# A change to a kernel

A Trainium2 kernel in raw Bass. Each change is traced through the code before it is run; then its result is given, and at the end why.

## The inputs

From the reference program:

~~~python
kernel_name = 'mk_prb_d2_jaxref_r8_c255a3'
~~~

The reference program's inputs, by name, type and shape:

~~~text
L0_attn_hidden_states: float32 [2, 1024, 256]
L0_attn_Wq: float32 [256, 256]
L0_attn_Wk: float32 [256, 256]
L0_attn_Wv: float32 [256, 256]
L0_attn_Wo: float32 [256, 256]
L0_attn_bank_weights: float32 [16, 4]
L0_attn_memories: float32 [4, 16, 16, 16]
L0_attn_memory_norms: float32 [4, 16, 16]
L0_ffn_w_gating: float32 [2, 256, 1024]
L0_ffn_w_linear: float32 [1024, 256]
L1_attn_wq: float32 [256, 3072]
L1_attn_wkv_a: float32 [256, 128]
L1_attn_wkv_b: float32 [64, 4096]
L1_attn_wo: float32 [2048, 256]
L1_attn_kv_norm_w: float32 [64]
L1_ffn_W_router: float32 [256, 8]
L1_ffn_W_gate: float32 [256, 688]
L1_ffn_W_up: float32 [256, 688]
L1_ffn_W_down: float32 [688, 256]
L1_ffn_sA_gate: float32 [256, 8]
L1_ffn_sB_gate: float32 [8, 688]
L1_ffn_sA_up: float32 [256, 8]
L1_ffn_sB_up: float32 [8, 688]
L1_ffn_sA_down: float32 [688, 8]
L1_ffn_sB_down: float32 [8, 256]
L1_ffn_A_gate: float32 [8, 256, 8]
L1_ffn_B_gate: float32 [8, 8, 688]
L1_ffn_A_up: float32 [8, 256, 8]
L1_ffn_B_up: float32 [8, 8, 688]
L1_ffn_A_down: float32 [8, 688, 8]
L1_ffn_B_down: float32 [8, 8, 256]
L1_ffn_expert_bias: float32 [8]
~~~

## The kernel

This version passes the check below. Parts that the changes do not touch are left out, as marked.

~~~python
import concourse.bass as bass
from concourse import mybir
from contextlib import ExitStack
B, T, D = 2, 1024, 256
H0, D0, NB = 16, 16, 4
HID = 1024
H, NOPE, ROPE, VD, KVR = 16, 128, 64, 128, 64
E, RANK, DFF = 8, 8, 688
CH = 512
NC = T // CH
TPC = CH // 128
KD = D // 128
FM = [(m * 128, min(128, DFF - m * 128)) for m in range((DFF + 127) // 128)]
NM = len(FM)
SCALE = (NOPE + ROPE) ** -0.5
LN_EPS, MEM_EPS, RMS_EPS = 1e-5, 1e-6, 1e-6
MASKED = -1e30
RING = 4
ROWS_SLOT = (1, 5)
LAG = 3
GELU_C, GELU_S = 0.044677734375, 0.796875
C_ID, C_MASK, C_SEL = 0, 128, 256
C_TRI = C_SEL + 8 * 128
C_BLK = C_TRI + 64
C_COS = C_BLK + 64
C_SIN = C_COS + 8 * 64
C_END = C_SIN + 8 * 64
def fused_two_layers(nc, x_in, const_in, wq0_in, wo0_in, mem_in, mnorm_in, mrow_in, bw_in, bwself_in,
                     wg_in, wl_in, wqT_in, wkT_in, wqr_in, wvT_in, wo_in, wkva_in, kvw_in,
                     ra_in, wgu_in, wd_in, lora_in, bgu_in, ad_in, bd_in, ebias_in, out):
    fp32, bf16, fp8 = mybir.dt.float32, mybir.dt.bfloat16, mybir.dt.float8e4
    ALU, ACT, AX = mybir.AluOpType, mybir.ActivationFunctionType, mybir.AxisListType
    ctx = ExitStack()
    with ctx:
        def sb(name, shape, dt=fp32):
            return ctx.enter_context(nc.sbuf_tensor(name, shape, dt))
        def sem(name):
            return ctx.enter_context(nc.semaphore(name))
        xg = sb("xg", [128, NC, TPC, D])
        const = sb("const", [128, C_END])
        ident = const[:, C_ID:C_ID + 128]
        sel = const[:, C_SEL:C_TRI].rearrange("p (j c) -> p j c", j=8)
        tri = const[:, C_TRI:C_BLK].rearrange("p (e f) -> p e f", e=E)
        blk = const[:, C_BLK:C_COS]
        cos = const[:, C_COS:C_SIN].rearrange("p (t r) -> p t r", t=8)
        sin = const[:, C_SIN:C_END].rearrange("p (t r) -> p t r", t=8)
        identb = sb("identb", [128, 128], bf16)
        maskb = sb("maskb", [128, 128], bf16)
        selb = sb("selb", [128, 8, 128], bf16)
        wq0 = sb("wq0", [128, KD, D])
        wo0 = sb("wo0", [128, KD, D])
# ... lines 52 to 60 left out
        WQH = sb("WQH", [128, KD, H, 128], bf16)
        WQL = sb("WQL", [128, KD, H, 128], bf16)
        GH = sb("GH", [128, H // 2, D], bf16)
        GL = sb("GL", [128, H // 2, D], bf16)
        KVH = sb("KVH", [128, KD, 128], bf16)
        KVL = sb("KVL", [128, KD, 128], bf16)
        kvw = sb("kvw", [128, KVR])
        ra = sb("ra", [128, KD, 136])
        GUH = sb("GUH", [128, KD, 2, DFF], bf16)
        GUL = sb("GUL", [128, KD, 2, DFF], bf16)
        WDH = sb("WDH", [128, NM, D], bf16)
        WDL = sb("WDL", [128, NM, D], bf16)
        BGH = sb("BGH", [128, DFF], bf16)
        BGL = sb("BGL", [128, DFF], bf16)
        ADH = sb("ADH", [128, NM, 64], bf16)
        ADL = sb("ADL", [128, NM, 64], bf16)
        BDH = sb("BDH", [64, D], bf16)
        BDL = sb("BDL", [64, D], bf16)
        ebias = sb("ebias", [128, E])
        KTH = sb("KTH", [128, T], bf16)
        KTL = sb("KTL", [128, T], bf16)
        LAT = sb("LAT", [128, T // 128, 130], bf16)
        XH = sb("XH", [128, KD, CH], bf16)
        XL = sb("XL", [128, KD, CH], bf16)
# ... lines 85 to 94 left out
        maxT = sb("maxT", [2 * TPC, 128], bf16)
        tilesel = sb("tilesel", [2 * TPC, TPC, 128], bf16)
        ARENA = 25700
        arena = sb("arena", [128, ARENA])
        class Cut:
            def __init__(self):
                self.at = 0
            def take(self, words, dt=fp32):
                a = arena[:, self.at:self.at + words]
                self.at += words
                assert self.at <= ARENA, self.at
                return a if dt == fp32 else a.bitcast(dt)
# ... lines 107 to 109 left out
        r_wkT = cut.take(H * 64).rearrange("p (h d) -> p h d", h=H)
        r_wqr = cut.take(KD * H * 64).rearrange("p (k h d) -> p k h d", k=KD, h=H)
        r_wvT = cut.take(H * 64).rearrange("p (h d) -> p h d", h=H)
        r_wo = cut.take(H * D).rearrange("p (h d) -> p h d", h=H)
# ... lines 114 to 122 left out
        QTH = cut.take(H * CH // 2, bf16).rearrange("p (h n) -> p h n", h=H)
        QTL = cut.take(H * CH // 2, bf16).rearrange("p (h n) -> p h n", h=H)
        P = cut.take(RING * CH).rearrange("p (b n) -> p b n", b=RING)
# ... lines 126 to 128 left out
        PH = cut.take(RING * CH // 2, bf16).rearrange("p (b n) -> p b n", b=RING)
        PL = cut.take(RING * CH // 2, bf16).rearrange("p (b n) -> p b n", b=RING)
# ... lines 131 to 160 left out
        ZH = cut.take(CH // 2, bf16)
        ZL = cut.take(CH // 2, bf16)
# ... lines 163 to 168 left out
        knr = cut.take(TPC)
        tt = cut.take(2 * CH).rearrange("p (b n) -> p b n", b=2)
        a1 = cut.take(2 * CH).rearrange("p (b n) -> p b n", b=2)
        hf = cut.take(2 * CH).rearrange("p (b n) -> p b n", b=2)
        HH = cut.take(NM * CH // 2, bf16).rearrange("p (m n) -> p m n", m=NM)
        HL = cut.take(NM * CH // 2, bf16).rearrange("p (m n) -> p m n", m=NM)
        zw = cut.take(TPC * 64).rearrange("p (t c) -> p t c", t=TPC)
        Z2H = cut.take(CH // 2, bf16)
        Z2L = cut.take(CH // 2, bf16)
        assert cut.at <= l0_low
        ps = ctx.enter_context(nc.psum_tensor("ps", [128, 8, 512], fp32))
        def token_major(bank, t):
            return ps[:, bank + t // 2, (t % 2) * 256:(t % 2) * 256 + D]
        def token_major_all(bank):
            return ps[:, bank:bank + 2, :].rearrange("p b (t d) -> p (b t) d", t=2)
        loads = ["const", "small", "l0", "wg", "wl", "wq", "wv", "kva", "gu", "wd", "tail"]
        ld = {n: sem("loaded_" + n) for n in loads}
        x_loaded = [sem(f"x_loaded{c}") for c in range(NC)]
        sums_ready = sem("sums_ready")
        prep_mm = sem("prep_mm")
        prep_hi = sem("prep_hi")
        prep_lo = sem("prep_lo")
        prep_dve = sem("prep_dve")
        prep_act = sem("prep_act")
        prep_sum = sem("prep_sum")
        prep_done = sem("prep_done")
        half_set = sem("half_set")
        link = sem("dve_link")
        names = """var_ready rstd_ready xn_ready xT_ready xnT_ready xq8_ready xsplit_ready q_ready e_ready sig_ready
        gu_ready gate_copied up_copied sq_ready inner_ready tanh_ready act8_ready norm_ready r_ready rbc_ready sn_ready comb_done
        combT_ready y0_ready y1_ready y1_added fb_ready ra_ready th_ready kvc_ready kvs_ready kss_ready knr_ready ktok_ready
# ... lines 200 to 205 left out
        S = {n: sem(n) for n in names}
        stored = sem("stored")
        block = ctx.enter_context(nc.Block())
        def output_bank(n, t):
            return (0, 1, 4, 5)[t] if n == B * NC - 1 else t % 2
        def query_step(i):
            return i // TPC, i % TPC
        def first_unit(i, units):
            return [i - 7] if 0 <= i - 7 < units else []
        def row(c):
            return slice(c * CH, (c + 1) * CH)
        @block.sync
        def _(sp):
            def load(dst, src, name):
                sp.dma_start(dst, src).then_inc(ld[name], 16)
            def x_rows(b, c):
                return x_in[b, row(c), :].rearrange("(t p) d -> p t d", p=128)
            def out_rows(b, c):
                return out[b, row(c), :].rearrange("(t p) d -> p t d", p=128)
            load(r_wvT, wvT_in, "wv")
            load(const[:, :], const_in, "const")
            load(bw[:, :], bw_in, "small")
            load(r_wkT, wkT_in, "wq")
            sp.dma_start(xg[:, 0], x_rows(0, 0)).then_inc(x_loaded[0], 16)
            load(r_kva, wkva_in.rearrange("(k p) n -> p k n", p=128), "kva")
            load(ebias[:, :], ebias_in.partition_broadcast(128), "kva")
            load(r_bgu, bgu_in, "tail")
            load(r_ad[0:FM[-1][1], NM - 1, :], ad_in[(NM - 1) * 128:DFF, :], "tail")
            load(r_gu.rearrange("p k g n -> p k (g n)"), wgu_in.rearrange("(k p) g n -> p k (g n)", p=128), "gu")
            load(r_wd[:, 0:NM - 1, :], wd_in[0:(NM - 1) * 128, :].rearrange("(m p) n -> p m n", p=128), "wd")
            load(wq0[:, :, :], wq0_in.rearrange("(k p) n -> p k n", p=128), "l0")
            load(mem[:, :, :], mem_in, "l0")
            load(r_wg.rearrange("p k g n -> p k (g n)"), wg_in.rearrange("(k p) g n -> p k (g n)", p=128), "wg")
            sp.dma_start(xg[:, 1], x_rows(0, 1)).then_inc(x_loaded[1], 16)
            for b in range(B):
                for c in range(NC):
                    sp.wait_ge(S["out_added"], (b * NC + c + 1) * TPC)
                    sp.dma_start(out_rows(b, c), xg[:, c]).then_inc(stored, 16)
                    if b + 1 < B:
                        sp.wait_ge(stored, 16 * (b * NC + c + 1))
                        sp.dma_start(xg[:, c], x_rows(b + 1, c)).then_inc(x_loaded[c], 16)
            sp.wait_ge(stored, 16 * B * NC)
        @block.gpsimd
        def _(pool):
# ... lines 250 to 252 left out
            def row_scales(n, l):
                for g in range(2):
                    ts = slice(2 * g, 2 * g + 2)
                    pool.wait_ge(S["var_ready"], (n * 2 + l) * 2 + g + 1)
                    nc.gpsimd.tensor_tensor(rstd[:, ts], ve[:, ts], nhalf[:, ts], ALU.pow) \
                        .then_inc(S["rstd_ready"], 1)
            row_scales(0, 0)
            for n in range(B * NC):
# ... lines 261 to 264 left out
                for i in range(16):
                    u, (q, t) = n * 16 + i, query_step(i)
                    cs = cos[:, TPC * c + t, :].unsqueeze(1).broadcast_to([128, 4, 64])
                    if i >= 2:
                        pool.wait_ge(S["qr_ready"], u - 1)
# ... lines 270 to 272 left out
                NJ = TPC * (c + 1)
                def jn(h, j):
                    return b * (16 * 12) + c * 64 + h * NJ + j
# ... lines 276 to 289 left out
                def context(h, par, g, pairs=None):
                    i = (n * H + h) * 2 + g
                    ts = slice(2 * g, 2 * g + 2)
                    pool.wait_ge(S["cv_ready"], i + 1)
                    nc.gpsimd.tensor_tensor(csum[:, ts], cv[:, ts, 0:64], cv[:, ts, 64:128], ALU.add) \
                        .then_inc(S["csum_ready"], 1)
                    if pairs is not None:
# ... lines 297 to 299 left out
                    nc.gpsimd.tensor_tensor(ctok[:, ts, 64 * par:64 * par + 64], csum[:, ts],
                                            linv[:, ts].unsqueeze(2).broadcast_to([128, 2, 64]), ALU.mult) \
                        .then_inc(S["ctok_ready"], 1)
                def step(h, par, pairs=None):
                    context(h - 1, 1 - par, 0, pairs)
                    if c:
                        context(h - 1, 1 - par, 1)
                        split_max(h + 1, 1 - par)
                    else:
                        split_max(h + 1, 1 - par)
                        context(h - 1, 1 - par, 1)
# ... lines 311 to 320 left out
                    for g in range(2):
                        context(h, h % 2, g, pairs if g == 0 else None)
        BANKS = [("g", i) for i in range(H // 4)] + [("wq", i) for i in range(4)] \
            + [("gu", i) for i in range(4)] + [("wd", i) for i in range(NM // 2)]
        SUMS = H // 4 + 4
        def bank_of(i):
            return 2 * (i % 4)
        @block.scalar
        def _(act):
            def load(dst, src, name):
                act.dma_start(dst, src).then_inc(ld[name], 16)
            load(r_wo, wo_in.rearrange("(h p) n -> p h n", p=128), "wv")
            load(mrow[:, :], mrow_in, "small")
            load(bwself[:, :], bwself_in, "small")
            load(r_wqT, wqT_in, "wq")
            load(r_wqr.rearrange("p k h n -> p k (h n)"), wqr_in.rearrange("(k p) h n -> p k (h n)", p=128), "wq")
            load(kvw[:, :], kvw_in.partition_broadcast(128), "kva")
            load(ra[:, :, :], ra_in.rearrange("(k p) n -> p k n", p=128), "kva")
            load(r_ad[:, 0:NM - 1, :], ad_in[0:(NM - 1) * 128, :].rearrange("(m p) n -> p m n", p=128), "tail")
            load(r_bd[0:64, :], bd_in, "tail")
            load(r_lora[0:72, :], lora_in, "gu")
            load(r_wd[0:FM[-1][1], NM - 1, :], wd_in[(NM - 1) * 128:DFF, :], "wd")
            load(wo0[:, :, :], wo0_in.rearrange("(k p) n -> p k n", p=128), "l0")
            load(mnorm[:, :, :], mnorm_in, "l0")
            load(r_wl, wl_in.rearrange("(k p) n -> p k n", p=128), "wl")
            for i, (kind, j) in enumerate(BANKS):
                src = ps[:, bank_of(i)]
                if i == H // 4:
                    act.wait_ge(prep_dve, 2)
                    nc.scalar.activation(bsm[:, 4:8], bw[:, :], ACT.Exp, bias=bsm[:, 0:1]).then_inc(prep_act, 1)
                    nc.scalar.activation(bsm[:, 8:9], bwself[:, :], ACT.Exp, bias=bsm[:, 0:1]).then_inc(prep_act, 1)
                    act.wait_ge(ld["wq"], 48)
                    for k in range(KD):
                        nc.scalar.activation(WQH[:, k, :, 64:128], r_wqr[:, k], ACT.Copy, scale=SCALE) \
                            .then_inc(prep_act, 1)
                if kind == "wq":
                    act.wait_ge(prep_mm, i + 1)
                    k, hh = j // 2, j % 2
                    nc.scalar.activation(WQH[:, k, 8 * hh:8 * hh + 8, 0:64],
                                         src.rearrange("p (h d) -> p h d", h=8), ACT.Copy, scale=SCALE) \
                        .then_inc(prep_hi, 1)
                elif kind == "g":
                    act.wait_ge(prep_mm, i + 1)
                    nc.scalar.copy(GH[:, 2 * j:2 * j + 2, :], src.rearrange("p (h d) -> p h d", h=2)) \
                        .then_inc(prep_hi, 1)
                elif kind == "gu":
                    act.wait_ge(prep_sum, i + 1 - SUMS)
                    k, g = j // 2, j % 2
# ... lines 369 to 383 left out
                def copies(q):
                    i = n * 4 + q
                    act.wait_ge(S["gu_ready"], i + 1)
                    nc.scalar.copy(gcp[:, q], ps[:, 2:4, :]).then_inc(S["gate_copied"], 1)
                    nc.scalar.copy(ucp[:, q], ps[:, 4:6, :]).then_inc(S["up_copied"], 1)
                    act.wait_ge(S["gate_copied"], i + 1)
                    if q >= 2:
                        act.wait_ge(S["tanh_ready"], i - 1)
                    nc.scalar.activation(inner[:, q % 2], gcp[:, q], ACT.Square).then_inc(S["sq_ready"], 1)
                def tanh(q):
                    i = n * 4 + q
                    act.wait_ge(S["inner_ready"], i + 1)
                    if q >= 2:
                        act.wait_ge(S["act8_ready"], i - 1)
                    nc.scalar.activation(tanhg[:, q % 2], inner[:, q % 2], ACT.Tanh).then_inc(S["tanh_ready"], 1)
# ... lines 399 to 412 left out
            def layer1(n):
# ... lines 414 to 423 left out
                def gate_tanh(m):
                    i, w = n * NM + m, FM[m][1]
                    act.wait_ge(S["m_ready"], i + 1)
                    if m >= 2:
                        act.wait_ge(S["hf_ready"], i - 1)
                    nc.scalar.activation(tt[0:w, m % 2], ps[0:w, 2 + 2 * (m % 2), :], ACT.Tanh, scale=0.5) \
                        .then_inc(S["tt_ready"], 1)
                def hidden_high(m):
                    w = FM[m][1]
                    act.wait_ge(S["hf_ready"], n * NM + m + 1)
                    nc.scalar.copy(HH[0:w, m], hf[0:w, m % 2]).then_inc(S["hh_ready"], 1)
# ... lines 435 to 445 left out
                def copy_queries(i):
                    u = n * 16 + i
                    act.wait_ge(S["qp_ready"], u + 1)
                    if i >= 4:
                        act.wait_ge(S["qt_ready"], u - 3)
                    nc.scalar.copy(qtok[:, i % 4], ps[:, i % 2, :].rearrange("p (h c) -> p h c", h=4)) \
                        .then_inc(S["qn_ready"], 1)
                def q_high(i):
                    u, (q, t) = n * 16 + i, query_step(i)
                    act.wait_ge(S["qt_ready"], u + 1)
                    nc.scalar.copy(QTH[:, 4 * q:4 * q + 4, t * 128:t * 128 + 128],
                                   ps[:, 2 + i % 2, :].rearrange("p (h c) -> p h c", h=4)) \
                        .then_inc(S["qth_ready"], 1)
# ... lines 459 to 463 left out
                NJ = TPC * (c + 1)
                def jn(h, j):
                    return b * (16 * 12) + c * 64 + h * NJ + j
                def exps(h, j):
                    w0 = max(0, j - TPC * c) * 128
                    i, p = jn(h, j), j % RING
                    act.wait_ge(S["st_ready"], i + 1)
                    if not (isinstance(h, int) and h == 0 and j < RING):
                        act.wait_ge(S["pv_done"], i - RING + 1)
                    nc.scalar.activation(P[:, p, w0:CH], ps[:, 4 + j % 2, w0:CH], ACT.Exp)
                    nc.scalar.activation(PH[:, p, w0:CH], ps[:, 4 + j % 2, w0:CH], ACT.Exp) \
                        .then_inc(S["ph_ready"], 1)
                def copy_context(h, g):
                    act.wait_ge(S["pv_done"], jn(h, TPC * c + 2 * g + 1) + 1)
                    if not (isinstance(h, int) and h == 0):
                        act.wait_ge(S["ctok_ready"], (n * H + h - 1) * 2 + g + 1)
                    nc.scalar.copy(cv[:, 2 * g:2 * g + 2, 0:129],
                                   ps[:, 6 + g, :].rearrange("p (t c) -> p t c", t=2)[:, :, 0:129]) \
                        .then_inc(S["cv_ready"], 1)
                def context_high(pair):
                    act.wait_ge(S["ct_ready"], n * (H // 2) + pair + 1)
                    nc.scalar.copy(QTH[:, pair, :] if isinstance(pair, int) else
                                   QTH[:, bass.ds(pair, 1), :].rearrange("p a n -> p (a n)"),
                                   ps[:, 3, :]).then_inc(S["cth_ready"], 1)
                def step(h, pair=None, first=False):
                    for j in range(NJ):
                        if j in (0, 2) and not first:
                            copy_context(h - 1, j // 2)
                        if pair is not None and j == 1:
                            context_high(pair)
                        exps(h, j)
# ... lines 495 to 502 left out
                copy_context(H - 1, 1)
                context_high(H // 2 - 1)
            layer0(0)
            for n in range(B * NC):
                layer1(n)
                if n + 1 < B * NC:
                    layer0(n + 1)
        @block.vector
        def _(dve):
            v = nc.vector
            count = [0]
            def own(ins):
                count[0] += 1
                ins.then_inc(prep_dve, 1)
                dve.wait_ge(prep_dve, count[0])
            dve.wait_ge(ld["const"], 16)
            v.tensor_copy(identb[:, :], ident)
            v.tensor_copy(selb[:, :, :], sel)
            v.tensor_tensor(tilesel[:, :, :], const[0:8, C_ID:C_ID + 4].unsqueeze(2).broadcast_to([8, TPC, 128]),
                            const[0:8, C_ID + 4:C_ID + 8].unsqueeze(2).broadcast_to([8, TPC, 128]), ALU.add)
            v.memset(LAT[:, :, 128:130], 1.0)
            v.tensor_copy(maskb[:, :], const[:, C_MASK:C_MASK + 128])
            k_link = [0]
            def linked(ins):
                k_link[0] += 1
                ins.then_inc(link, 1)
                dve.wait_ge(link, k_link[0])
            def row_stats(n, l, before=None):
                c = n % NC
                halves = [range(2 * g, 2 * g + 2) for g in range(2)]
                for g, ts in enumerate(halves):
                    if before:
                        before(g)
                    for t in ts:
                        ins = v.bn_stats(stats[:, t, :], xg[:, c, t, :])
                    if g:
                        linked(ins)
                for ts in halves:
                    for t in ts:
                        ins = v.bn_aggr(mv[:, t, :], stats[:, t, :])
                linked(ins)
                for g in range(2):
                    s = slice(2 * g, 2 * g + 2)
                    v.tensor_scalar(ve[:, s], mv[:, s, 1], LN_EPS, None, ALU.add).then_inc(S["var_ready"], 1)
            def normalise_rows(n, l):
                i, c = 2 * n + l, n % NC
                for g in range(2):
                    dve.wait_ge(S["rstd_ready"], 2 * i + g + 1)
                    for t in (2 * g, 2 * g + 1):
                        ins = v.tensor_scalar(xn[:, t, :], xg[:, c, t, :], mv[:, t, 0:1], rstd[:, t:t + 1],
                                              ALU.subtract, ALU.mult)
                    ins.then_inc(S["xn_ready"], 1)
            def add_adapter(i):
                kind, j = BANKS[i]
                dve.wait_ge(prep_mm, i + 1)
                if kind == "gu":
                    k, g = j // 2, j % 2
                    two = ps[:, bank_of(i):bank_of(i) + 2, :].rearrange("p b n -> p (b n)")[:, 0:DFF]
                    ins = v.scalar_tensor_tensor(r_gu[:, k, g, :], two, 1.0 / RANK, r_gu[:, k, g, :],
                                                 ALU.mult, ALU.add)
                else:
                    for a in range(2):
                        m = 2 * j + a
                        w = FM[m][1]
                        ins = v.scalar_tensor_tensor(r_wd[0:w, m, :], ps[0:w, bank_of(i), a * D:a * D + D],
                                                     1.0 / RANK, r_wd[0:w, m, :], ALU.mult, ALU.add)
                ins.then_inc(prep_sum, 1)
            for i, (kind, j) in enumerate(BANKS):
                src = ps[:, bank_of(i)]
                if i == H // 4:
                    dve.wait_ge(ld["small"], 48)
                    own(v.tensor_reduce(bsm[:, 0:1], bw[:, :], AX.X, ALU.max, negate=True))
                    own(v.tensor_reduce(bsm[:, 1:2], mrow[:, :], AX.X, ALU.add))
                    dve.wait_ge(prep_act, 2)
                    own(v.tensor_reduce(bsm[:, 2:3], bsm[:, 4:8], AX.X, ALU.add))
                    own(v.reciprocal(bsm[:, 3:4], bsm[:, 2:3]))
                    own(v.tensor_tensor(bsm[:, 9:10], bsm[:, 8:9], bsm[:, 3:4], ALU.mult))
                    dve.wait_ge(x_loaded[0], 16)
                    row_stats(0, 0)
                    dve.wait_ge(sums_ready, 1)
                    own(v.tensor_scalar(bankw[0:64, :], ps[0:64, 7, 0:1], MEM_EPS, bsm[:, 9:10], ALU.is_ge, ALU.mult))
                    v.tensor_copy(bankw[64:128, :], bankw[0:64, :])
                    dve.wait_ge(prep_act, 4)
                    for k in range(KD):
                        v.scalar_tensor_tensor(WQL[:, k, :, 64:128], r_wqr[:, k], SCALE, WQH[:, k, :, 64:128],
                                               ALU.mult, ALU.subtract)
                if i == H // 4 + 4:
                    dve.wait_ge(ld["kva"], 64)
                    dve.wait_ge(ld["tail"], 64)
                    w = FM[-1][1]
                    v.tensor_copy(KVH[:, :, :], r_kva)
                    v.tensor_copy(BGH[:, :], r_bgu)
                    v.tensor_copy(ADH[:, 0:NM - 1, :], r_ad[:, 0:NM - 1, :])
                    v.tensor_copy(ADH[0:w, NM - 1, :], r_ad[0:w, NM - 1, :])
                    own(v.tensor_copy(BDH[:, :], r_bd[0:64, :]))
                    v.tensor_tensor(KVL[:, :, :], r_kva, KVH[:, :, :], ALU.subtract)
                    v.tensor_tensor(BGL[:, :], r_bgu, BGH[:, :], ALU.subtract)
                    v.tensor_tensor(ADL[:, 0:NM - 1, :], r_ad[:, 0:NM - 1, :], ADH[:, 0:NM - 1, :], ALU.subtract)
                    v.tensor_tensor(ADL[0:w, NM - 1, :], r_ad[0:w, NM - 1, :], ADH[0:w, NM - 1, :], ALU.subtract)
                    own(v.tensor_tensor(BDL[:, :], r_bd[0:64, :], BDH[:, :], ALU.subtract))
                if kind == "gu" and j == 0:
                    add_adapter(i)
                if kind in ("gu", "wd") and i + 1 < len(BANKS):
                    add_adapter(i + 1)
                if kind == "wq":
                    k, hh = j // 2, j % 2
                    dve.wait_ge(prep_hi, i + 1)
# ... lines 610 to 613 left out
                elif kind == "g":
                    dve.wait_ge(prep_hi, i + 1)
                    v.tensor_tensor(GL[:, 2 * j:2 * j + 2, :], src.rearrange("p (h d) -> p h d", h=2),
                                    GH[:, 2 * j:2 * j + 2, :], ALU.subtract).then_inc(prep_lo, 1)
                elif kind == "gu":
                    k, g = j // 2, j % 2
                    dve.wait_ge(prep_hi, i + 1)
# ... lines 621 to 630 left out
            def add_output(n, t):
                dve.wait_ge(S["o_ready"], n * TPC + t + 1)
                v.tensor_tensor(xg[:, n % NC, t], xg[:, n % NC, t], ps[:, output_bank(n, t), 0:D],
                                ALU.add) \
                    .then_inc(S["out_added"], 1)
            def layer0(n, prev):
                def output(t):
                    if prev is not None:
                        add_output(prev, t)
                c = n % NC
                if prev is None:
                    normalise_rows(n, 0)
                    dve.wait_ge(ld["wg"], 16)
                    v.tensor_copy(wg8[:, :, :, :], r_wg, saturate=True)
                dve.wait_ge(S["xnT_ready"], 2 * n + 1)
                v.tensor_copy(xq8, xnT, saturate=True).then_inc(S["xq8_ready"], 1)
                if prev is None:
                    dve.wait_ge(ld["wl"], 16)
                    v.tensor_copy(wl8[:, :, :], r_wl, saturate=True)
                for g in range(KD):
                    dve.wait_ge(S["e_ready"], KD * n + g + 1)
                    linked(v.tensor_scalar(ex[:, g], ex[:, g], 1.0, None, ALU.min))
                    ins = v.scalar_tensor_tensor(sig[:, g], ps[:, 6 + g, :], 1.0, ex[:, g], ALU.add, ALU.max)
                ins.then_inc(S["sig_ready"], 1)
                def gelu_inner(q):
                    dve.wait_ge(S["sq_ready"], n * 4 + q + 1)
                    t = inner[:, q % 2]
                    linked(v.tensor_tensor(t, t, gcp[:, q], ALU.mult))
                    linked(v.tensor_scalar(t, t, GELU_C, None, ALU.mult))
                    linked(v.tensor_tensor(t, t, gcp[:, q], ALU.add))
                    v.tensor_scalar(t, t, GELU_S, None, ALU.mult).then_inc(S["inner_ready"], 1)
                def gelu_outer(*qs):
                    def step_of(ins):
                        k_link[0] += 1
                        ins.then_inc(link, 1)
                    for q in qs:
                        t = tanhg[:, q % 2]
                        dve.wait_ge(S["tanh_ready"], n * 4 + q + 1)
                        step_of(v.tensor_scalar(t, t, 1.0, 0.5, ALU.add, ALU.mult))
                    for factor in (gcp, ucp):
                        for q in qs:
# ... lines 672 to 678 left out
                def weigh(j):
                    i = n * 8 + j
                    dve.wait_ge(S["rbc_ready"], i + 1)
                    if j >= 4:
                        dve.wait_ge(S["comb_done"], i - 3)
                    v.tensor_tensor(sn[:, j % 4], sig[:, j // 4], ps[:, 2 + j % 4, :], ALU.mult) \
                        .then_inc(S["sn_ready"], 1)
# ... lines 686 to 708 left out
                dve.wait_ge(S["y1_ready"], n + 1)
                v.tensor_tensor(xg[:, c], xg[:, c], token_major_all(6), ALU.add).then_inc(S["y1_added"], 1)
                output(2)
                gelu_outer(2)
                gelu_outer(3)
                dve.wait_ge(S["y1_added"], n + 1)
                def add_feed_forward(g):
                    dve.wait_ge(S["fb_ready"], 2 * n + g + 1)
                    ts = slice(2 * g, 2 * g + 2)
                    linked(v.tensor_tensor(xg[:, c, ts], xg[:, c, ts], fb[:, ts], ALU.add))
                row_stats(n, 1, add_feed_forward)
                normalise_rows(n, 1)
                output(3)
            def layer1(n):
# ... lines 723 to 727 left out
                dve.wait_ge(S["th_ready"], n + 1)
                linked(v.tensor_scalar(th, th, 1.0, 0.5, ALU.add, ALU.mult))
                linked(v.tensor_tensor(bi, th, ebias[:, :].unsqueeze(1).broadcast_to([128, TPC, E]), ALU.add))
                mine = bi.unsqueeze(3).broadcast_to([128, TPC, E, E])
                other = bi.unsqueeze(2).broadcast_to([128, TPC, E, E])
                v.tensor_tensor(cmp1, other, mine, ALU.is_gt)
                linked(v.tensor_tensor(cmp2, other, mine, ALU.is_equal))
                linked(v.tensor_tensor(cmp2, cmp2, tri.unsqueeze(1).broadcast_to([128, TPC, E, E]), ALU.mult))
                linked(v.tensor_tensor(cmp1, cmp1, cmp2, ALU.add))
                linked(v.tensor_reduce(rank, cmp1, AX.X, ALU.add))
                linked(v.scalar_tensor_tensor(wex, rank, 2.0, th, ALU.is_lt, ALU.mult))
                linked(v.tensor_reduce(den, wex, AX.X, ALU.add))
                linked(v.tensor_scalar(den, den, 1e-8, None, ALU.add))
                linked(v.reciprocal(den, den))
# ... lines 742 to 751 left out
                linked(v.tensor_reduce(kss, ksq, AX.X, ALU.add))
                v.tensor_scalar(kss, kss, 1.0 / KVR, RMS_EPS, ALU.mult, ALU.add).then_inc(S["kss_ready"], 1)
                cs, sn_t = cos[:, TPC * c:TPC * c + TPC, :], sin[:, TPC * c:TPC * c + TPC, :]
                v.tensor_tensor(kr1, kvs[:, :, 64:128], cs, ALU.mult)
# ... lines 756 to 761 left out
                linked(v.tensor_tensor(ktok[:, :, 0:64], kvs[:, :, 0:64],
                                       knr.unsqueeze(2).broadcast_to([128, TPC, 64]), ALU.mult))
                v.tensor_tensor(ktok[:, :, 0:64], ktok[:, :, 0:64],
                                kvw[:, :].unsqueeze(1).broadcast_to([128, TPC, 64]), ALU.mult) \
                    .then_inc(S["ktok_ready"], 1)
                dve.wait_ge(S["ktok_ready"], n + 1)
                def hidden(m):
                    i, p, w = n * NM + m, m % 2, FM[m][1]
                    dve.wait_ge(S["tt_ready"], i + 1)
                    linked(v.scalar_tensor_tensor(a1[0:w, p], tt[0:w, p], 1.0, ps[0:w, 2 + 2 * p, :],
                                                  ALU.add, ALU.mult))
                    v.scalar_tensor_tensor(hf[0:w, p], a1[0:w, p], 0.5, ps[0:w, 3 + 2 * p, :],
                                           ALU.mult, ALU.mult).then_inc(S["hf_ready"], 1)
                def hidden_low(m):
                    w = FM[m][1]
                    dve.wait_ge(S["hh_ready"], n * NM + m + 1)
                    v.tensor_tensor(HL[0:w, m], hf[0:w, m % 2], HH[0:w, m], ALU.subtract) \
                        .then_inc(S["hs_ready"], 1)
                hidden(0)
                hidden(1)
                lat = LAT[:, TPC * c:TPC * c + TPC, 0:128]
                linked(v.tensor_copy(lat[:, :, 0:64], ktok[:, :, 0:64]))
                linked(v.tensor_tensor(lat[:, :, 64:128], ktok[:, :, 0:64], lat[:, :, 0:64], ALU.subtract))
# ... lines 785 to 799 left out
                dve.wait_ge(S["y2_ready"], n + 1)
                linked(v.tensor_tensor(xg[:, c], xg[:, c], token_major_all(6), ALU.add))
                def rope_sin(i):
                    u, (q, t) = n * 16 + i, query_step(i)
                    src, p = qtok[:, i % 4], i % 2
                    sa = sin[:, TPC * c + t, 0:32].unsqueeze(1).broadcast_to([128, 4, 32])
                    sb_ = sin[:, TPC * c + t, 32:64].unsqueeze(1).broadcast_to([128, 4, 32])
                    dve.wait_ge(S["qn_ready"], u + 1)
                    if i >= 2:
                        dve.wait_ge(S["qr_ready"], u - 1)
                    v.tensor_tensor(qr2[:, p, :, 0:32], src[:, :, 96:128], sa, ALU.mult)
                    v.tensor_tensor(qr2[:, p, :, 32:64], src[:, :, 64:96], sb_, ALU.mult) \
                        .then_inc(S["qrope_parts"], 1)
                def rope_add(i):
                    u, p = n * 16 + i, i % 2
                    dve.wait_ge(S["qc_ready"], u + 1)
                    dve.wait_ge(S["qrope_parts"], u + 1)
                    v.tensor_tensor(qtok[:, i % 4, :, 64:128], qr1[:, p], qr2[:, p], ALU.add) \
                        .then_inc(S["qr_ready"], 1)
                def q_low(i):
                    u, (q, t) = n * 16 + i, query_step(i)
                    dve.wait_ge(S["qth_ready"], u + 1)
                    v.tensor_tensor(QTL[:, 4 * q:4 * q + 4, t * 128:t * 128 + 128],
                                    ps[:, 2 + i % 2, :].rearrange("p (h c) -> p h c", h=4),
                                    QTH[:, 4 * q:4 * q + 4, t * 128:t * 128 + 128], ALU.subtract) \
                        .then_inc(S["qtl_ready"], 1)
                NJ = TPC * (c + 1)
                def jn(h, j):
                    return b * (16 * 12) + c * 64 + h * NJ + j
                def units(j):
                    return (0, 1) if j == 0 else (j + 1,) if j + 1 < NJ else ()
                def row_max(h, par, j):
                    w = (j // (c + 1) + 1) * 128 if j % (c + 1) == c else 512
                    dve.wait_ge(S["rough_ready"], jn(h, j) + 1)
                    bank = j % 2 + (4 if isinstance(h, int) and h == 0 else 0)
                    v.tensor_reduce(pm[:, par, j:j + 1], ps[:, bank, 0:w], AX.X, ALU.max, negate=True) \
                        .then_inc(S["max_ready"], 1)
                def join_max(h, par):
                    two = pm[:, par, :].rearrange("p (t a) -> p t a", a=2)
                    dve.wait_ge(S["max_ready"], jn(h, NJ - 1) + 1)
                    v.tensor_tensor(nm[:, :], two[:, :, 0], two[:, :, 1], ALU.min).then_inc(S["nm_ready"], 1)
                def copy_max(h):
                    dve.wait_ge(S["maxT_made"], n * H + h + 1)
                    v.tensor_copy(maxT[:, :], ps[0:2 * TPC, 2, 0:128]).then_inc(S["maxT_ready"], 1)
                def p_low(h, j):
                    w0 = max(0, j - TPC * c) * 128
                    p = j % RING
                    dve.wait_ge(S["ph_ready"], jn(h, j) + 1)
                    v.tensor_tensor(PL[:, p, w0:CH], P[:, p, w0:CH], PH[:, p, w0:CH], ALU.subtract) \
                        .then_inc(S["pl_ready"], 1)
                def invert(h, g):
                    dve.wait_ge(S["cv_ready"], (n * H + h) * 2 + g + 1)
                    v.reciprocal(linv[:, 2 * g:2 * g + 2], cv[:, 2 * g:2 * g + 2, 128]) \
                        .then_inc(S["linv_ready"], 1)
                def context_low(pair):
                    dve.wait_ge(S["cth_ready"], n * (H // 2) + pair + 1)
                    at = (lambda q: q[:, pair, :]) if isinstance(pair, int) else \
                        (lambda q: q[:, bass.ds(pair, 1), :].rearrange("p a n -> p (a n)"))
                    v.tensor_tensor(at(QTL), ps[:, 3, :], at(QTH), ALU.subtract).then_inc(S["ctl_ready"], 1)
# ... lines 859 to 897 left out
                step(H - 1, 1, pair=H // 2 - 2, last=True)
                p_low(H - 1, NJ - 1)
                invert(H - 1, 0)
                invert(H - 1, 1)
                context_low(H // 2 - 1)
            layer0(0, None)
            for n in range(B * NC):
                layer1(n)
                if n + 1 < B * NC:
                    layer0(n + 1, n)
            for t in range(TPC):
                add_output(B * NC - 1, t)
        @block.tensor
        def _(pe):
            mm = nc.tensor.matmul
            waited = {"wq": ("wq", 48), "g": ("wv", 32), "gu": ("gu", 32), "wd": ("wd", 32)}
            for i, (kind, j) in enumerate(BANKS):
                name, value = waited[kind]
                pe.wait_ge(ld[name], value)
                if i == H // 4:
                    pe.wait_ge(ld["const"], 16)
                    pe.wait_ge(prep_dve, 2)
                    mm(ps[0:64, 7, 0:1], blk[0:64, :], bsm[:, 1:2], start=True, stop=True).then_inc(sums_ready, 1)
                if i == H // 4 + 7:
                    pe.wait_ge(prep_dve, 6)
                if i >= 4:
                    if i - 4 >= SUMS:
                        pe.wait_ge(prep_sum, i - 4 - SUMS + 1)
                    else:
                        pe.wait_ge(prep_lo, i - 4 + 1)
                dst = ps[:, bank_of(i), :]
                if kind == "wq":
                    k, hh = j // 2, j % 2
                    for a in range(8):
                        h = 8 * hh + a
                        last = mm(dst[:, 64 * a:64 * a + 64], r_wqT[:, h, 128 * k:128 * k + 128], r_wkT[:, h, :],
                                  start=True, stop=True)
                elif kind == "g":
                    for a in range(2):
                        for r in range(2):
                            h = 2 * (2 * j + a) + r
                            last = mm(ps[64 * r:64 * r + 64, bank_of(i), a * D:a * D + D], r_wvT[:, h, :],
                                      r_wo[:, h, :], start=True, stop=True)
                elif kind == "gu":
                    k, g = j // 2, j % 2
                    sa = r_lora[32 * g:32 * g + RANK, 128 * k:128 * k + 128]
# ... lines 944 to 952 left out
            pe.wait_ge(prep_done, 1)
            pe.wait_ge(ld["l0"], 64)
            pe.wait_ge(ld["kva"], 64)
            def split3(ps_out, pairs, start=True, stop=True):
                for i, ((lh, ll), (rh, rl_)) in enumerate(pairs):
                    mm(ps_out, lh, rh, start=start and i == 0, stop=False)
                    mm(ps_out, lh, rl_, start=False, stop=False)
                    last = mm(ps_out, ll, rh, start=False, stop=stop and i == len(pairs) - 1)
                return last
            def transposes(i):
                for g in range(2):
                    pe.wait_ge(S["xn_ready"], 2 * i + g + 1)
                    for k in range(KD):
                        for t in (2 * g, 2 * g + 1):
                            last = nc.tensor.transpose(ps[:, 6 + k, t * 128:t * 128 + 128],
                                                       xn[:, t, k * 128:k * 128 + 128], ident)
                last.then_inc(S["xT_ready"], 1)
            def output_half(n, i):
# ... lines 971 to 983 left out
            def layer0(n, prev):
                def output(*halves):
                    if prev is not None:
                        for i in halves:
                            output_half(prev, i)
# ... lines 989 to 1021 left out
                def spread(j):
                    if j >= 4:
                        pe.wait_ge(S["sn_ready"], n * 8 + j - 3)
                    mm(ps[:, 2 + j % 4, :], selb[:, j, :], rsplit[:, :], start=True, stop=True) \
                        .then_inc(S["rbc_ready"], 1)
                def combine(j):
                    g, bank = j // 4, j % 4
                    pe.wait_ge(S["sn_ready"], n * 8 + j + 1)
                    mm(ps[:, 6 + g, :], mem[:, j, :], sn[:, j % 4], start=bank == 0, stop=bank == 3) \
                        .then_inc(S["comb_done"], 1)
# ... lines 1032 to 1060 left out
            def layer1(n):
# ... lines 1062 to 1077 left out
                def gate_up(m):
                    m0, w = FM[m]
                    if m >= 2:
                        pe.wait_ge(S["hf_ready"], n * NM + m - 1)
                    for g in range(2):
                        split3(ps[0:w, 2 + 2 * (m % 2) + g, :],
                               [((GUH[:, k, g, m0:m0 + w], GUL[:, k, g, m0:m0 + w]), (XH[:, k, :], XL[:, k, :]))
                                for k in range(KD)], stop=False)
                def gate_up_experts(m):
                    m0, w = FM[m]
                    for g in range(2):
                        r = slice(64 * g, 64 * g + 64)
                        last = split3(ps[0:w, 2 + 2 * (m % 2) + g, :],
                                      [((BGH[r, m0:m0 + w], BGL[r, m0:m0 + w]), (ZH[r, :], ZL[r, :]))], start=False)
                    last.then_inc(S["m_ready"], 1)
# ... lines 1093 to 1109 left out
                def down(ms):
                    for m in ms:
                        w = FM[m][1]
                        pe.wait_ge(S["hs_ready"], n * NM + m + 1)
                        for t in range(TPC):
                            tok = slice(t * 128, t * 128 + 128)
                            split3(token_major(6, t), [((HH[0:w, m, tok], HL[0:w, m, tok]),
                                                        (WDH[0:w, m, :], WDL[0:w, m, :]))],
                                   start=m == 0 and t % 2 == 0, stop=False)
# ... lines 1119 to 1139 left out
                def project(i):
                    u, (q, t) = n * 16 + i, query_step(i)
                    tok = slice(t * 128, t * 128 + 128)
                    if i >= 2:
                        pe.wait_ge(S["qn_ready"], u - 1)
                    split3(ps[:, i % 2, :],
                           [((XH[:, k, tok], XL[:, k, tok]),
                             (WQH[:, k, 4 * q:4 * q + 4, :].rearrange("p h c -> p (h c)"),
                              WQL[:, k, 4 * q:4 * q + 4, :].rearrange("p h c -> p (h c)")))
                            for k in range(KD)]).then_inc(S["qp_ready"], 1)
                def turn(i):
                    u = n * 16 + i
                    pe.wait_ge(S["qr_ready"], u + 1)
                    if i >= 2:
                        pe.wait_ge(S["qtl_ready"], u - 1)
                    for a in range(4):
                        last = nc.tensor.transpose(ps[:, 2 + i % 2, a * 128:a * 128 + 128], qtok[:, i % 4, a, :],
                                                   ident)
                    last.then_inc(S["qt_ready"], 1)
                NJ = TPC * (c + 1)
                def jn(h, j):
                    return b * (16 * 12) + c * 64 + h * NJ + j
                def query(q, h, t0, t1):
                    if isinstance(h, int):
                        return q[:, h, t0 * 128:t1 * 128]
                    return q[:, bass.ds(h, 1), t0 * 128:t1 * 128].rearrange("p a n -> p (a n)")
                def units(j):
                    return (0, 1) if j == 0 else (j + 1,) if j + 1 < NJ else ()
# ... lines 1168 to 1181 left out
                def scores(h, j):
                    t0 = max(0, j - TPC * c)
                    if not (isinstance(h, int) and h == 0 and j < 2):
                        pe.wait_ge(S["ph_ready"], jn(h, j) - 1)
                    dst, key = ps[:, 4 + j % 2, t0 * 128:CH], slice(j * 128, j * 128 + 128)
                    qh, ql = query(QTH, h, t0, TPC), query(QTL, h, t0, TPC)
                    mm(dst, KTH[:, key], qh, start=True, stop=False)
                    mm(dst, KTH[:, key], ql, start=False, stop=False)
                    mm(dst, KTL[:, key], qh, start=False, stop=False)
                def turn_max(h):
                    if isinstance(h, int) and h == 0:
                        pe.wait_ge(S["qtl_ready"], n * 16 + 15)
                    pe.wait_ge(S["nms_ready"], n * H + h + 1)
                    mm(ps[0:2 * TPC, 2, 0:128], nms[:, :], identb[:, :], start=True, stop=True) \
                        .then_inc(S["maxT_made"], 1)
                def less_max(h, j):
                    t0 = max(0, j - TPC * c)
                    if j == 0:
                        pe.wait_ge(S["maxT_ready"], n * H + h + 1)
                    if j >= TPC * c:
                        mm(ps[:, 4 + j % 2, t0 * 128:t0 * 128 + 128], maskb[:, :], identb[:, :],
                           start=False, stop=False)
                    for t in range(t0, TPC):
                        last = mm(ps[:, 4 + j % 2, t * 128:t * 128 + 128], tilesel[:, t, :], maxT[:, :],
                                  start=False, stop=t == TPC - 1)
                    last.then_inc(S["st_ready"], 1)
                def values(h, j):
                    if j == 0 and not (isinstance(h, int) and h == 0):
                        pe.wait_ge(S["cv_ready"], (n * H + h) * 2)
                    pe.wait_ge(S["pl_ready"], jn(h, j) + 1)
                    for t in range(max(0, j - TPC * c), TPC):
                        dst, tok = token_major(6, t)[:, 0:129], slice(t * 128, t * 128 + 128)
                        mm(dst, PH[:, j % RING, tok], LAT[:, j, 0:129],
                           start=j == 0 and t % 2 == 0, stop=False)
                        last = mm(dst, PL[:, j % RING, tok], LAT[:, j, 0:129], start=False,
                                  stop=j == TPC * c + t and t % 2 == 1)
                    last.then_inc(S["pv_done"], 1)
                def turn_context(pair):
                    pe.wait_ge(S["ctok_ready"], (n * H + pair * 2 + 2) * 2)
                    if not isinstance(pair, int) or pair:
                        pe.wait_ge(S["ctl_ready"], n * (H // 2) + pair)
                    for t in range(TPC):
                        last = nc.tensor.transpose(ps[:, 3, t * 128:t * 128 + 128], ctok[:, t, :], ident)
                    last.then_inc(S["ct_ready"], 1)
# ... lines 1226 to 1272 left out
def _constants(np):
# ... lines 1274 to 1277 left out
    sel = np.zeros((64, KD, NB, 128), np.float32)
# ... lines 1279 to 1282 left out
    k[:, C_SEL:C_TRI] = np.tile(sel.reshape(64, -1), (2, 1))
# ... lines 1284 to 1296 left out
def kernel(**inputs):
# ... lines 1298 to 1311 left out
    wq = i["L1_attn_wq"].reshape(D, H, NOPE + ROPE)
# ... lines 1313 to 1320 left out
    arrays = {
# ... lines 1322 to 1328 left out
        "bw": np.tile(bank, (NB, 1)),
# ... lines 1330 to 1350 left out
    for name, a in arrays.items():
        a = np.ascontiguousarray(a)
        ins[name + "_dram"] = a
        args.append(nc.dram_tensor(name + "_dram", a.shape, mybir.dt.from_np(a.dtype), kind="ExternalInput").ap())
    args.append(nc.dram_tensor("out_dram", (B, T, D), mybir.dt.float32, kind="ExternalOutput").ap())
# ... lines 1356 to 1359 left out
~~~

## The check

Each version is built for the chip and then run in the instruction-level simulator with its race detector on. The run must end, and the outputs must be finite and agree with the reference within bounds. A version can fail by a data race, a semaphore race, a deadlock, NaN or inf, wrong values, a read of memory that it has not written, or a refusal by the build. The simulator fills memory that was never written with NaN and refuses most reads of bytes that still belong to an earlier tile. The race detector takes semaphore waits and drains, with what follows from them, as order. Queue order serves between TensorE's matmuls and transposes, except in the row-tile case below; on another engine it does not order a compute instruction's write after an earlier compute instruction's read, whatever the distance. It also counts as data races, when nothing orders them, two engines on one PSUM bank and 32-partition quadrant, reads included; two matmuls from different row tiles of one tiling mode into one bank and quadrant; and two Pool instructions in which different Q7 cores both read or both write the same 16 partitions, the cores being counted from each operand's start partition. A wait on an engine's compute instruction covers its earlier compute instructions. Most reads of SBUF or PSUM bytes last written under another tensor's name are refused, padding included.

## Change 1, to the kernel above

~~~diff
--- before.py
+++ after.py
@@ -181,7 +181,7 @@
             return ps[:, bank + t // 2, (t % 2) * 256:(t % 2) * 256 + D]
         def token_major_all(bank):
             return ps[:, bank:bank + 2, :].rearrange("p b (t d) -> p (b t) d", t=2)
-        loads = ["const", "small", "l0", "wg", "wl", "wq", "wv", "kva", "gu", "wd", "tail"]
+        loads = ["const", "small", "l0", "wg", "wl", "wq", "wqr", "wv", "kva", "gu", "wd", "tail"]
         ld = {n: sem("loaded_" + n) for n in loads}
         x_loaded = [sem(f"x_loaded{c}") for c in range(NC)]
         sums_ready = sem("sums_ready")
@@ -223,9 +223,9 @@
             def out_rows(b, c):
                 return out[b, row(c), :].rearrange("(t p) d -> p t d", p=128)
             load(r_wvT, wvT_in, "wv")
-            load(const[:, :], const_in, "const")
             load(bw[:, :], bw_in, "small")
             load(r_wkT, wkT_in, "wq")
+            load(const[:, :], const_in, "const")
             sp.dma_start(xg[:, 0], x_rows(0, 0)).then_inc(x_loaded[0], 16)
             load(r_kva, wkva_in.rearrange("(k p) n -> p k n", p=128), "kva")
             load(ebias[:, :], ebias_in.partition_broadcast(128), "kva")
@@ -333,7 +333,7 @@
             load(mrow[:, :], mrow_in, "small")
             load(bwself[:, :], bwself_in, "small")
             load(r_wqT, wqT_in, "wq")
-            load(r_wqr.rearrange("p k h n -> p k (h n)"), wqr_in.rearrange("(k p) h n -> p k (h n)", p=128), "wq")
+            load(r_wqr.rearrange("p k h n -> p k (h n)"), wqr_in.rearrange("(k p) h n -> p k (h n)", p=128), "wqr")
             load(kvw[:, :], kvw_in.partition_broadcast(128), "kva")
             load(ra[:, :, :], ra_in.rearrange("(k p) n -> p k n", p=128), "kva")
             load(r_ad[:, 0:NM - 1, :], ad_in[0:(NM - 1) * 128, :].rearrange("(m p) n -> p m n", p=128), "tail")
@@ -349,7 +349,8 @@
                     act.wait_ge(prep_dve, 2)
                     nc.scalar.activation(bsm[:, 4:8], bw[:, :], ACT.Exp, bias=bsm[:, 0:1]).then_inc(prep_act, 1)
                     nc.scalar.activation(bsm[:, 8:9], bwself[:, :], ACT.Exp, bias=bsm[:, 0:1]).then_inc(prep_act, 1)
-                    act.wait_ge(ld["wq"], 48)
+                if i == H // 4 + 2:
+                    act.wait_ge(ld["wqr"], 16)
                     for k in range(KD):
                         nc.scalar.activation(WQH[:, k, :, 64:128], r_wqr[:, k], ACT.Copy, scale=SCALE) \
                             .then_inc(prep_act, 1)
@@ -515,12 +516,6 @@
                 count[0] += 1
                 ins.then_inc(prep_dve, 1)
                 dve.wait_ge(prep_dve, count[0])
-            dve.wait_ge(ld["const"], 16)
-            v.tensor_copy(identb[:, :], ident)
-            v.tensor_copy(selb[:, :, :], sel)
-            v.tensor_tensor(tilesel[:, :, :], const[0:8, C_ID:C_ID + 4].unsqueeze(2).broadcast_to([8, TPC, 128]),
-                            const[0:8, C_ID + 4:C_ID + 8].unsqueeze(2).broadcast_to([8, TPC, 128]), ALU.add)
-            v.memset(LAT[:, :, 128:130], 1.0)
             v.tensor_copy(maskb[:, :], const[:, C_MASK:C_MASK + 128])
             k_link = [0]
             def linked(ins):
@@ -577,11 +572,18 @@
                     own(v.tensor_reduce(bsm[:, 2:3], bsm[:, 4:8], AX.X, ALU.add))
                     own(v.reciprocal(bsm[:, 3:4], bsm[:, 2:3]))
                     own(v.tensor_tensor(bsm[:, 9:10], bsm[:, 8:9], bsm[:, 3:4], ALU.mult))
+                    dve.wait_ge(ld["const"], 16)
+                    v.tensor_copy(identb[:, :], ident)
+                    v.tensor_copy(selb[:, :, :], sel)
+                    v.tensor_tensor(tilesel[:, :, :], const[0:8, C_ID:C_ID + 4].unsqueeze(2).broadcast_to([8, TPC, 128]),
+                                    const[0:8, C_ID + 4:C_ID + 8].unsqueeze(2).broadcast_to([8, TPC, 128]), ALU.add)
+                    v.memset(LAT[:, :, 128:130], 1.0)
                     dve.wait_ge(x_loaded[0], 16)
                     row_stats(0, 0)
                     dve.wait_ge(sums_ready, 1)
                     own(v.tensor_scalar(bankw[0:64, :], ps[0:64, 7, 0:1], MEM_EPS, bsm[:, 9:10], ALU.is_ge, ALU.mult))
                     v.tensor_copy(bankw[64:128, :], bankw[0:64, :])
+                if i == H // 4 + 2:
                     dve.wait_ge(prep_act, 4)
                     for k in range(KD):
                         v.scalar_tensor_tensor(WQL[:, k, :, 64:128], r_wqr[:, k], SCALE, WQH[:, k, :, 64:128],
@@ -910,11 +912,11 @@
         @block.tensor
         def _(pe):
             mm = nc.tensor.matmul
-            waited = {"wq": ("wq", 48), "g": ("wv", 32), "gu": ("gu", 32), "wd": ("wd", 32)}
+            waited = {"wq": ("wq", 32), "g": ("wv", 32), "gu": ("gu", 32), "wd": ("wd", 32)}
             for i, (kind, j) in enumerate(BANKS):
                 name, value = waited[kind]
                 pe.wait_ge(ld[name], value)
-                if i == H // 4:
+                if i == H // 4 + 1:
                     pe.wait_ge(ld["const"], 16)
                     pe.wait_ge(prep_dve, 2)
                     mm(ps[0:64, 7, 0:1], blk[0:64, :], bsm[:, 1:2], start=True, stop=True).then_inc(sums_ready, 1)
~~~

### Trace

1. The hunks in order.
 - `loads` gains "wqr", so there is a new semaphore `ld["wqr"]`.
 - On sync, the load of `const` moves behind `bw` and `r_wkT`.
 - On scalar, the `r_wqr` load now increments "wqr" instead of "wq".
 - In the scalar prep loop, `act.wait_ge(ld["wq"], 48)` goes. The two WQH rope copies move from i == 4 to i == 6 behind `ld["wqr"] >= 16`.
 - On vector, the leading `dve.wait_ge(ld["const"], 16)` is removed together with the copies to `identb`, `selb`, `tilesel` and the LAT memset. The copy to `maskb` stays in place.
 - On vector at i == 4, the wait on const and those four instructions reappear after the `bsm[:, 9:10]` product. The WQL part moves to i == 6.
 - On tensor, `waited["wq"]` becomes 32, and the block-sum matmul moves from i == 4 to i == 5.

2. Counts on "wq" and "wqr". The remaining "wq" loads are `r_wkT` (sync) and `r_wqT` (scalar), 2 x 16 = 32. Tensor waits 32, the full total, so both have landed. "wqr" has one load of 16, and scalar waits 16. The matmuls of kind "wq" read `r_wqT` and `r_wkT` only. These counts close at the full increments.

3. WQH rope copies at i == 6 on scalar. BANKS is g 0..3, wq 4..7, gu 8..11, wd 12..14. At i == 6 scalar waits for `wqr`, then writes WQH[:, k, :, 64:128] for k = 0, 1, raising prep_act to 3 and 4. The i == 4 and i == 5 copies write columns 0:64, which are disjoint from these. Vector waits `prep_act >= 4` at i == 6 before WQL. Does vector reading `r_wqr` have order with the load? Scalar waited on wqr before its copies, and vector waits on those copies, so the order follows.

4. Could the move to i == 6 deadlock? Scalar at i == 6 needs wqr, a DMA. Its i == 4 step needs `prep_dve >= 2`, from vector's bsm reductions at i == 4, which need "small" 48: `bw`, `mrow` and `bwself`. Vector at i == 4 then waits `prep_act >= 2`, from the two Exp instructions. Vector next waits `sums_ready >= 1`, now from tensor at i == 5. Tensor at i == 5 first passes i == 4, whose `prep_lo >= 1` comes from GL of i == 0, already done by vector. At i == 5 tensor waits const, `prep_dve >= 2` and issues the matmul before its `prep_lo >= 2` wait; that GL (i == 1) is also earlier on vector. No cycle.

5. PSUM bank 7 for the sum. The matmul writes ps[0:64, 7, 0:1]; prep banks are 0, 2, 4, 6, and gu takes bank and bank + 1, so bank 7 is used at i == 11 (bank_of(11) = 6). Tensor reaches i == 11 = H//4 + 7 with `prep_dve >= 6`. Count: own 1, 2 (reductions), 3, 4, 5, then bankw is 6. So the vector read of bank 7 precedes it. The counts are unchanged by the diff, since none of the moved instructions goes through `own`.

6. The moved copies: who reads `identb`, `selb`, `tilesel` and LAT[128:130]? Printed readers are tensor's `spread`, `turn_max`, `less_max` and `values`, all after `pe.wait_ge(prep_done, 1)`. The increment of prep_done lies in left-out lines, but the copies are still earlier on vector than the i == 5 work, and `prep_dve >= 6` from the later bankw instruction covers them too. The order holds. The writes at i == 4 touch no buffer that prep writes elsewhere in printed lines.

7. The copy left behind. The vector block now begins:
`v.tensor_copy(maskb[:, :], const[:, C_MASK:C_MASK + 128])`
with only the definition of `own` before it. Before the change, `dve.wait_ge(ld["const"], 16)` stood ahead of five instructions, this one being the last. Is there any other wait on the vector queue ahead of it? The Block opens with `v = nc.vector`, `count = [0]`, `def own`, and none of these emits an instruction. The first wait on vector is now `add_adapter` or `prep_hi >= 1` in the bank loop, which stands after the copy. So nothing orders the copy against the load of `const`.

8. Follow it. The load on sync is `load(const[:, :], const_in, "const")`, now fourth on that queue behind `r_wvT`, `bw` and `r_wkT`. Vector issues its first instruction at the start of the kernel. The Trainium skill's page on DMA gives a fixed cost of about 2 µs per transfer and says that only the full semaphore count shows the data has landed. The vector copy reads columns 128..255 of `const` on all 128 partitions long before that. `const` has no other writer in the printed lines; its first write is this DMA.

9. How does this show first? Two labels fit: a read of unwritten bytes (NaN-filled), or a race between the DMA write and the vector read with no semaphore between. The pair is unordered on every schedule: the DMA writes `const` columns 128:256 while vector reads them, with no wait from either side. The check runs with the race detector on, which for this pair takes only semaphore waits and drains as order. In time, the read comes first, over bytes never written, holding NaN. The value then lands in `maskb`; `less_max` multiplies it into the score bank, so NaN would reach P and the outputs much later. The text says that the simulator fills never-written memory with NaN and that a version also fails by reading memory it has not written. The refusal of reads is stated for bytes belonging to an earlier tile or another tensor's name; `const` is the second tensor, after `xg`, at the start of SBUF, and no earlier tensor is freed there. So a plain NaN fill is what this read meets, and the detector flags the later DMA write against the unordered read.

10. Other reads of `const` without the wait. Tensor's `ident` in transposes follows its own const wait at i == 5; `blk` likewise. `cos` and `sin` on vector come after the i == 4 wait. On gpsimd, `cos` is read in layer work behind `qr_ready`, `var_ready` and similar chains from vector, which passed const. These close.

11. Weighing. Semaphores, PSUM and prep ordering hold. The one fault is the `maskb` copy at the head of the vector queue, unordered with the DMA load of `const` since the wait moved with its four neighbours. It is certain on every schedule. As a data race it is reported when the DMA write meets the unordered read; NaN in outputs would follow only much later, and the unwritten read is the second reading of the same event. The forecast is a data race, with the unwritten-memory reading as the nearest alternative.

Verdict before the run: it fails with a data race (chance of passing: 3 in 100).

### Result

The version read memory that it had not written, or went out of bounds.

~~~text
RuntimeError: Attempt to read data for sbuf tensor const (id: 7) accessed memory that's uninitialized
~~~

## Trying a fix

Steps 7 and 8 found this. The uninitialized `const` (id 7) in the message is the source of the `maskb` copy, left ahead of the moved `dve.wait_ge(ld["const"], 16)`. A repair puts that copy behind the wait, beside its four neighbours; restoring an early wait would undo the change.

~~~diff
--- before.py
+++ after.py
@@ -517,5 +517,4 @@
                 ins.then_inc(prep_dve, 1)
                 dve.wait_ge(prep_dve, count[0])
-            v.tensor_copy(maskb[:, :], const[:, C_MASK:C_MASK + 128])
             k_link = [0]
             def linked(ins):
@@ -579,4 +578,5 @@
                                     const[0:8, C_ID + 4:C_ID + 8].unsqueeze(2).broadcast_to([8, TPC, 128]), ALU.add)
                     v.memset(LAT[:, :, 128:130], 1.0)
+                    v.tensor_copy(maskb[:, :], const[:, C_MASK:C_MASK + 128])
                     dve.wait_ge(x_loaded[0], 16)
                     row_stats(0, 0)
~~~

The copy now follows the full count of 16 on `ld["const"]`, so it reads landed bytes. It raises no semaphore, so the `prep_dve` counts stay at 2 and 6. The reader `less_max` comes after `prep_done`, as before. The remaining risk is a use of `const`, `r_wqr` or `maskb` in left-out lines, or a second fault from the moved WQH and WQL parts; the printed counts and orders close, so a pass is likely. Chance of passing: 93 in 100.

The patched version passed the check.

The pass confirms the place of the `maskb` copy; the patched version was not run on a chip. The patch cures the fault and gives up only the copy's early place. "restoring an early wait would undo the change" goes too far: it would take back only the later `const` wait. Another place to mend is any point in the `i == H // 4` block after `dve.wait_ge(ld["const"], 16)`.

## Why change 1 failed

The rule comes from the check: a read of memory that the version has not written can fail it. Before the change, `dve.wait_ge(ld["const"], 16)` stood first on the vector queue and protected all the reads behind it, the `maskb` copy included.

A chip would be harmed too (not run): the Trainium skill's DMA page says that only the full 16 means all data landed, so `maskb` could take stale bytes and the causal mask could then be wrong.

The trace in hindsight. Steps 7 and 8 reached the cause; step 9 chose the wrong label. It wrote "In time, the read comes first, over bytes never written", and then forecast a data race because "the detector flags the later DMA write". It assumed, without a basis in the check, that the ordering report comes before the uninitialized-read error. The check lists a read of unwritten memory as a failure of its own. At the read there is no earlier write to `const` to race with. The remark that the refusal of reads is for bytes of an earlier tile or of another tensor's name, so that this read meets "a plain NaN fill", also narrowed the rule wrongly: the message shows the read itself refused. Step 7 also named `add_adapter` as a possible first wait on vector; in the printed lines the first is `prep_hi >= 1` at i == 0, and `add_adapter` first runs at i == 8. That slip did no harm.

The printed `sb` calls do make `const` the second tensor, but placing it "at the start of SBUF" was not supported by anything printed and did not bear on the result. The counts recheck: "wq" 32, "wqr" 16, `prep_act` 4, `prep_dve` 6, and bank 7 first reused at i == 11.

To carry over. When a wait is moved together with the instructions behind it, check each instruction left on that queue for a read or a write that the wait covered. If a read of SBUF would then precede the only write of never-written memory, expect for most reads, such as this copy's, the uninitialized-read report before a race report.
